# A change to a kernel

A Trainium2 kernel in raw Bass. Each change is traced through the code before it is run; then its result is given, and at the end why.

## The inputs

From the reference program:

~~~python
kernel_name = 'mk_gnn_preln_d4_gnn_r32_3cae65'
~~~

The reference program's inputs, by name, type and shape:

~~~text
x: float32 [3125, 128]
src: int32 [50000]
dst: int32 [50000]
edge_attr_64: float32 [50000, 64]
edge_weight: float32 [50000]
L0_gnn_fc_w: float32 [128, 128]
L0_gnn_fc_b: float32 [128]
L0_gnn_conv_w: float32 [2, 128, 128]
L0_gnn_conv_b: float32 [2, 128]
L0_gnn_bn_gamma: float32 [3, 128]
L0_gnn_bn_beta: float32 [3, 128]
L1_gnn_W_node: float32 [128, 128]
L1_gnn_W_edge: float32 [128, 64]
L1_gnn_a: float32 [4, 96]
L2_gnn_Wq: float32 [128, 128]
L2_gnn_bq: float32 [128]
L2_gnn_Wk: float32 [128, 128]
L2_gnn_bk: float32 [128]
L2_gnn_Wv: float32 [128, 128]
L2_gnn_bv: float32 [128]
L2_gnn_Wo: float32 [128, 128]
L2_gnn_bo: float32 [128]
L3_gnn_Wt: float32 [2, 128, 128]
L3_gnn_bt: float32 [2, 128]
L3_gnn_Wg: float32 [2, 128]
L3_gnn_bg: float32 [2]
~~~

## The kernel

This version passes the check below. Parts that the changes do not touch are left out, as marked.

~~~python
import concourse.bass as bass
from concourse import mybir
from contextlib import ExitStack
F32 = mybir.dt.float32
BF16 = mybir.dt.bfloat16
I32 = mybir.dt.int32
U32 = mybir.dt.uint32
ALU = mybir.AluOpType
ACT = mybir.ActivationFunctionType
AX = mybir.AxisListType.X
P = 128
D = 128
N = 3125
E = 50000
NB = (N + P - 1) // P
NP = NB * P
TAIL = N - (NB - 1) * P
LANES = 125
# ... lines 19 to 22 left out
TILES = (E // P + NB + 15) // 16 * 16
# ... lines 24 to 30 left out
REC = 8
R_SRC, R_DST, R_W, R_E = 0, 1, 2, 4
# ... lines 33 to 35 left out
EPS = 1e-5
# ... lines 37 to 89 left out
def there(g, before=GROUPS):
    return not isinstance(g, int) or 0 <= g < before
def gnn_kernel(nc, x, src, dst, edge_attr, edge_weight, fc_w, fc_b, conv_w, conv_b, bn_gamma, bn_beta,
               W_node, W_edge, a_vec, Wq, bq, Wk, bk, Wv, bv, Wo, bo, Wt, bt, Wg, bg, out):
    ctx = ExitStack()
    with ctx:
        def sb(name, shape, dt=F32):
            return ctx.enter_context(nc.sbuf_tensor(name, shape, dt))
        def sem(name):
            return ctx.enter_context(nc.semaphore(name))
# ... lines 100 to 111 left out
        X = sb("X", [P, NB, D])
        HN = sb("HN", [P, NB, D])
# ... lines 114 to 116 left out
        FT = pool2[:, 13104 - NP:13104]
# ... lines 118 to 122 left out
        QKV = big[:, 0:3 * NP].rearrange("p (b f) -> p b f", b=NB)
        ACC = sb("ACC", [P, NB * AW])
        acc3 = ACC[:, :].rearrange("p (b f) -> p b f", b=NB)
        M = sb("M", [P, NB * H])
        m3 = M[:, :].rearrange("p (b h) -> p b h", b=NB)
        stat = sb("stat", [P, 8, NB])
        lnst = M[:, 0:NB * 6].rearrange("p (b s) -> p b s", s=6)
# ... lines 130 to 135 stand in the diff
        edgetab = sb("edgetab", [P, 1678])
        etab = edgetab[:, 0:PAIRS * (P + 1) // 2].bitcast(BF16).rearrange("p (a e) -> p a e", e=P + 1)
        wraw = edgetab[:, 0:7 * D].rearrange("p (k d) -> p k d", d=D)
        lane_diag = edgetab[:, 7 * D:9 * D].bitcast(BF16).rearrange("p (t n) -> p t n", n=P)
# ... lines 140 to 142 left out
        wT = sb("wT", [P, 8, D])
# ... lines 144 to 149 left out
        bqkv = sb("bqkv", [P, 3, D])
# ... lines 151 to 208 left out
        last = sb("last", [P, TILES])
# ... lines 210 to 237 left out
        psum = ctx.enter_context(nc.psum_tensor("psum", [P, 4096], F32))
        bank = [psum[:, 512 * i:512 * (i + 1)] for i in range(8)]
# ... lines 240 to 278 left out
        s_rk = sem("s_rk")
        s_perm = sem("s_perm")
        s_sorted = sem("s_sorted")
        s_sign = sem("s_sign")
        s_recs = sem("s_recs")
# ... lines 284 to 289 stand in the diff
        s_ft = sem("s_ft")
        s_made = sem("s_made")
        s_zt = sem("s_zt")
        s_side = sem("s_side")
        s_side_read = sem("s_side_read")
# ... lines 295 to 308 left out
        s_qkv = sem("s_qkv")
        s_q = sem("s_q")
        s_kv = sem("s_kv")
# ... lines 312 to 363 left out
        s_dve = sem("s_dve")
# ... lines 365 to 375 left out
        T_CH = [(c, min(4, NB - 4 * c)) for c in range((NB + 3) // 4)]
        HALF = 4
        LNS = {0: 0, 3: 1, 4: 2, 6: 3}
# ... lines 379 to 394 left out
        CHUNKS = len(T_CH)
        def flow(*lanes):
            for slot in range(CHUNKS + max(lag for lag, _ in lanes)):
                for lag, work in lanes:
                    if 0 <= slot - lag < CHUNKS:
                        work(*T_CH[slot - lag])
# ... lines 401 to 403 left out
        def _(sp):
            sp.dma_start(e_dst[:, :], dst.rearrange("(p c) -> p c", p=LANES)).then_inc(s_load_e, 16)
            sp.dma_start(e_src[:, :], src.rearrange("(p c) -> p c", p=LANES)).then_inc(s_load_e, 16)
            sp.dma_start(e_w[:, :], edge_weight.rearrange("(p c) -> p c", p=LANES)).then_inc(s_load_e, 16)
            for k in range(2):
                sp.dma_start(wedge[:, k, :], W_edge).then_inc(s_load_a, 16)
            sp.wait_ge(s_abd0, 1)
# ... lines 411 to 414 left out
            for i in range(2):
                sp.dma_start(ea[:, i, :], ea_v[:, i * 1024:(i + 1) * 1024]).then_inc(s_ea[i], 16)
            sp.wait_ge(s_recdef, 1)
            sp.dma_start(rec_rows, recS[:, :, :].rearrange("p t r -> p (t r)")).then_inc(s_recinit, 16)
            sp.wait_ge(s_recinit, 16)
            sp.wait_ge(s_consts, 1)
            sp.dma_start(X[:, 0:NB - 1, :], x[0:(NB - 1) * P, :].rearrange("(b p) f -> p b f", p=P)).then_inc(s_load_x, 16)
            sp.dma_start(X[0:TAIL, NB - 1, :], x[(NB - 1) * P:N, :]).then_inc(s_load_x, 16)
            for k, v in enumerate([fc_b, conv_b[0], conv_b[1], bn_gamma[0], bn_gamma[1], bn_gamma[2],
                                   bn_beta[0], bn_beta[1], bn_beta[2]]):
                sp.dma_start(cols[:, k:k + 1], v.rearrange("(p o) -> p o", o=1)).then_inc(s_load_w, 16)
            for k, v in enumerate([bo, bt[0], bt[1], Wg[0], Wg[1]]):
                sp.dma_start(cols[:, 9 + k:10 + k], v.rearrange("(p o) -> p o", o=1)).then_inc(s_load_w, 16)
            for k, v in enumerate([bq, bk, bv]):
                sp.dma_start(bqkv[:, k, :], v.rearrange("(o f) -> o f", o=1).broadcast_to([P, D])).then_inc(s_load_w, 16)
            sp.dma_start(bgb[:, :], bg.rearrange("(o f) -> o f", o=1).broadcast_to([P, 2])).then_inc(s_load_w, 16)
            TABS = {0: TAB[:, :, 0:D], 1: TAB[:, :, 0:D], 2: TAB[:, :, 0:D + 4],
                    3: QKV[:, :, D:3 * D], 4: TAB[:, :, 0:D], 5: TAB[:, :, 0:D]}
            def store(to, of, landed, c, n):
                if n == 4:
                    sp.dma_start(to[c * 4 * P:(c + 1) * 4 * P, :].rearrange("(b p) f -> p b f", p=P), of[:, 4 * c:4 * c + 4, :]).then_inc(landed, 16)
                else:
                    sp.dma_start(to[c * 4 * P:N, :], of[0:TAIL, 4 * c, :]).then_inc(landed, 16)
            assert T_CH[-1] == (CHUNKS - 1, 1)
            for c, n in T_CH:
                sp.wait_ge(s_table, c + 1)
                store(tab_dram[0], TABS[0], s_stored[0], c, n)
            for r in range(3):
                sp.wait_ge(s_scat[r], 16 * G * ((COLS // G - 1 - r) // 3 + 1))
            sp.dma_start(recU[:, 0:EARLY, :].rearrange("p t r -> p (t r)"), rec_rows[:, 0:EARLY * REC]).then_inc(s_recf, 16)
            sp.dma_start(recU[:, EARLY:TILES, :].rearrange("p t r -> p (t r)"), rec_rows[:, EARLY * REC:TILES * REC]).then_inc(s_recl, 16)
            for k in range(1, len(PASSES)):
                for c, n in T_CH:
                    if k == 3:
                        sp.wait_ge(s_kv, 4 * c + n)
                    else:
                        sp.wait_ge(s_table, CHUNKS * (k if k < 3 else k - 1) + c + 1)
                    store(tab_dram[k], TABS[k], s_stored[k], c, n)
                if k == 1:
                    sp.wait_ge(s_dTc, 1)
                    tiles = dst_dram.rearrange("g (t e) -> (g t) e", e=P)
                    sp.dma_start(tiles[0:3 * P, :].rearrange("(c p) e -> p c e", p=P), dTb[:, 0:3, :]).then_inc(s_dst, 16)
                    sp.dma_start(tiles[3 * P:TILES, :], dTb[0:TILES - 3 * P, 3, :]).then_inc(s_dst, 16)
                    sp.wait_ge(s_dst, 32)
                if k in HEADS:
                    n0 = groups_before(k, ("part",))
                    for g in range(GROUPS):
                        if n0 or g >= 4:
                            sp.wait_ge(s_sq, n0 + g - 3)
                        sp.dma_start(dstb[:, g % 4, :, :].rearrange("p t n -> p (t n)"),
                                     dst_dram[g:g + 1, :].broadcast_to([P, G * P])).then_inc(s_dstb[g % 4], 16)
            for c, n in T_CH:
                sp.wait_ge(s_table, CHUNKS * (len(PASSES) - 1) + c + 1)
                store(out, X, s_out, c, n)
            sp.wait_ge(s_out, 16 * CHUNKS)
            for k in range(len(PASSES)):
                sp.wait_ge(s_stored[k], 16 * CHUNKS)
        @block.gpsimd
        def _(pool):
# ... lines 474 to 494 left out
            for k in range(len(PASSES)):
                pool.wait_ge(s_stored[k], 16 * CHUNKS)
# ... lines 497 to 518 left out
        def _(act):
            done = [0]
# ... lines 521 to 524 left out
            def link(ins):
                done[0] += 1
                ins.then_inc(s_act, 1)
                act.wait_ge(s_act, done[0])
            def positive(c, n):
                act.wait_ge(s_nodes, c + 1)
                f = FT[:, c * 512:c * 512 + n * P]
                nc.scalar.activation(f, f, ACT.Relu).then_inc(s_sum_in, 1)
            def spread_degrees(which, to):
# ... lines 534 to 536 left out
                for c, n in T_CH:
                    act.wait_ge(s_spread, CHUNKS * which + c + 1)
                    nc.scalar.activation(to[:, c * 512:c * 512 + n * P], bank[c % 2][:, 0:n * P], ACT.Copy).then_inc(s_spreadc, 1)
            def turned(stage, func=ACT.Copy):
                def work(c, n):
                    g = before(stage, c, TURNED)
                    act.wait_ge(s_turned, g + 1)
                    nc.scalar.activation(FT[:, c * 512:c * 512 + n * P], bank[g % 2][:, 0:n * P], func).then_inc(s_ft, 1)
                return work
            def made(stage, bias=None):
                def work(c, n):
                    g = before(stage, c, MADE)
                    act.wait_ge(s_made, g + 1)
                    to, of = ZT[:, c * 512:c * 512 + n * P], made_bank(stage, c)[:, 0:n * P]
                    if bias is None:
                        nc.scalar.activation(to, of, ACT.Copy).then_inc(s_zt, 1)
                    else:
                        nc.scalar.activation(to, of, ACT.Identity, bias=bias).then_inc(s_zt, 1)
                return work
            def gates(stage):
                def work(c, n):
                    g = before(stage, c, SIDE)
                    act.wait_ge(s_side, g + 1)
# ... lines 560 to 565 stand in the diff
            for i in range(NB - LOWER):
                if i >= 2:
                    act.wait_ge(s_cum, i - 1)
                nc.scalar.activation(signed[i % 2], e_blk[:, :], ACT.Sign, scale=-1.0, bias=mid[0:LANES, i:i + 1],
                                     accum_out=cum[:, i:i + 1]).then_inc(s_cum, 1)
# ... lines 571 to 593 left out
            def sort_records():
# ... lines 595 to 599 left out
                for i in steps(act, PAIRS):
                    for half in range(2):
# ... lines 602 to 607 left out
                        for j in range(G):
                            nc.scalar.activation(signs[:, half, j, :], bank[j // 4][:, (j % 4) * P:(j % 4 + 1) * P], ACT.Sign,
                                                 scale=-1.0, bias=key[:, bass.ds(G * g + j, 1)],
# ... lines 611 to 621 left out
            def root():
                answer(stat[:, 3, :], stat[:, 2, :], ACT.Sqrt)
            def part_pass(k):
# ... lines 625 to 628 left out
                def transposed(g, half, slot, loads):
# ... lines 630 to 634 left out
                    nc.scalar.activation(o, dstb[:, slot, :, :].rearrange("p t n -> p (t n)"), ACT.Square,
                                         scale=-1.0, bias=lane[:, 0:1]).then_inc(s_sq, 1)
                    act.wait_ge(s_sq, n0 + g + 1)
                    nc.scalar.activation(o, o, ACT.Relu, scale=-1.0, bias=ones[:, 0:1]).then_inc(s_oht, 1)
                def run_edges(p, which):
                    if p0 or there(p - 2):
                        act.wait_ge(s_full, p0 + p - 1)
                    nc.scalar.activation(rst2[:, which, :], etab[:, bass.ds(p, 1), :].rearrange("p a e -> p (a e)"), ACT.Copy).then_inc(s_rst, 1)
                def block_edges(p, which):
                    if p0 or there(p - 2):
                        act.wait_ge(s_ref, 5 * (p0 + p - 1))
                    nc.scalar.activation(newblk[:, which, 0:SLOTS * heads].rearrange("p (h t) -> p h t", t=SLOTS),
                                         mreset[:, bass.ds(SLOTS * p, SLOTS)].unsqueeze(1).to_broadcast([P, heads, SLOTS]), ACT.Copy).then_inc(s_newb, 1)
                def onehots(g, half):
# ... lines 649 to 651 left out
                    for j in range(G):
                        one = recS[:, bass.ds(G * g + j, 1), :].rearrange("p t r -> p (t r)")
                        nc.scalar.activation(OHF[:, half, j, :], iota[:, 0:P], ACT.Square, scale=-1.0,
                                             bias=one[:, R_DST:R_DST + 1]).then_inc(s_osq, 1)
                    act.wait_ge(s_osq, G * (n0 + g + 1))
                    o = OHF[:, half, :, :].rearrange("p t n -> p (t n)")
                    nc.scalar.activation(o, o, ACT.Relu, scale=-1.0, bias=ones[:, 0:1]).then_inc(s_ohf, 1)
                def exponents(p):
# ... lines 660 to 665 left out
                    for half in range(2):
# ... lines 667 to 671 left out
                        if k == 3:
                            nc.scalar.activation(to[:, :, sw + heads], last[:, bass.ds(2 * G * p + G * half, G)], ACT.Copy, scale=BIG).then_inc(s_mx, 1)
# ... lines 674 to 683 left out
                def factors(p, which):
# ... lines 685 to 688 left out
                    nc.scalar.activation(bank[6][:, 0:SLOTS * heads], factor[:, which, 0:SLOTS * heads], ACT.Exp).then_inc(s_factor, 1)
# ... lines 690 to 711 left out
                if k == 2:
                    act.wait_ge(s_kept, PAIRS)
                    for b0 in range(0, NB, G):
                        n = min(G, NB - b0)
                        _, lasts = nc.values_load_multi_w_load_instructions(
                            tlast_i[0:1, b0:b0 + n], engines=[act.engine], min_val=0, max_val=(PAIRS - 1) * 4 * SLOTS + SLOTS - 1,
                            skip_runtime_bounds_check_because="a block's last tile has a row of the table")
# ... lines 719 to 722 left out
            for c, n in enumerate([4, 3]):
                act.wait_ge(s_wt, c + 1)
                nc.scalar.activation(wT[:, 4 * c:4 * c + n, :].rearrange("p b f -> p (b f)"), bank[c][:, 0:n * P], ACT.Copy).then_inc(s_wtc, 1)
            root(); root()
            for layer in range(3):
                if layer == 0:
                    root()
                    flow((0, turned(0, ACT.Relu)), (1, only(0, root)), (1, made(0, cols[:, 0:1])))
                else:
                    flow((0, made(layer, cols[:, layer:layer + 1])))
                answer(bnv[:, 3:4], bnv[:, 2:3], ACT.Sqrt)
                act.wait_ge(s_bnv, layer + 1)
                for c, n in T_CH:
                    to = HT if layer == 0 else FT
                    nc.scalar.activation(to[:, c * 512:c * 512 + n * P], ZT[:, c * 512:c * 512 + n * P], ACT.Relu,
                                         scale=bnv[:, 5:6], bias=bnv[:, 6:7]).then_inc(s_relu, 1)
# ... lines 739 to 750 stand in the diff
            root()
            flow((0, turned(6, ACT.Relu)), (1, only(0, root)), (1, made(6, cols[:, 10:11])), (2, gates(6)))
            flow((0, positive), (2, made(7, cols[:, 11:12])), (3, gates(7)))
        @block.tensor
        def _(pe):
            def turn(stage):
                def work(c, n):
                    g = before(stage, c, TURNED)
                    if stage in LNS:
                        pe.wait_ge(s_normed, NB * LNS[stage] + 4 * c + n)
                    else:
                        pe.wait_ge(s_divided, c + 1)
                    if g >= 2:
                        pe.wait_ge(s_ft, g - 1)
                    for q in range(n):
                        last = nc.tensor.transpose(bank[g % 2][:, q * P:(q + 1) * P], HN[:, 4 * c + q, :], ident[:, :])
                    last.then_inc(s_turned, 1)
                return work
            def make(stage, w):
                def work(c, n):
                    g = before(stage, c, MADE)
                    if stage in (1, 2):
                        pe.wait_ge(s_weighted, before(stage, c, SUMS) + 1)
                    elif stage == 7:
                        pe.wait_ge(s_sum_in, c + 1)
                    else:
                        pe.wait_ge(s_ft, before(stage, c, TURNED) + 1)
                    if g >= 2:
                        pe.wait_ge(s_zt, g - 1)
                    nc.tensor.matmul(made_bank(stage, c)[:, 0:n * P], w, FT[:, c * 512:c * 512 + n * P], start=True, stop=True).then_inc(s_made, 1)
                return work
            def side(stage, of, column, width):
                def work(c, n):
                    g = before(stage, c, SIDE)
                    if stage == 3:
                        pe.wait_ge(s_ft, before(stage, c, TURNED) + 1)
                    else:
                        pe.wait_ge(s_zt, before(stage, c, MADE) + 1)
                    if g >= 2:
                        pe.wait_ge(s_side_read, g - 1)
                    if stage == 7 and c < 2:
                        pe.wait_ge(s_weighted, before(stage, 0, SUMS) + 4 + c)
                    for q in range(n):
                        last = nc.tensor.matmul(side_bank(stage, c)[:, q * width:(q + 1) * width], of[:, (4 * c + q) * P:(4 * c + q + 1) * P], column,
                                                start=True, stop=True)
                    last.then_inc(s_side, 1)
                return work
            def back(stage):
                def work(c, n):
                    g = before(stage, c, MADE)
                    if stage == 0:
                        pe.wait_ge(s_relu, c + 1)
                    elif stage < 3:
                        pe.wait_ge(s_hadd, CHUNKS * (stage - 1) + c + 1)
                    else:
                        pe.wait_ge(s_zt, g + 1)
                    if g >= 2:
                        pe.wait_ge(s_taken, g - 1)
                    if stage == 7 and c < 2:
                        pe.wait_ge(s_weighted, before(stage, 0, SUMS) + 2 + c)
                    of = HT if stage < 3 else ZT
                    for q in range(n):
                        last = nc.tensor.transpose(back_bank(stage, c)[:, q * P:(q + 1) * P], of[:, (4 * c + q) * P:(4 * c + q + 1) * P], ident[:, :])
                    last.then_inc(s_back, 1)
                return work
# ... lines 816 to 820 left out
            def spread_degrees(which):
                if which:
                    pe.wait_ge(s_sums, 3 * groups_before(len(PASSES), ("part",)))
                for c, n in T_CH:
                    g = CHUNKS * which + c
                    if c >= 2:
                        pe.wait_ge(s_spreadc, g - 1)
                    for q in range(n):
                        last = nc.tensor.matmul(bank[c % 2][:, q * P:(q + 1) * P], ident[0:NB, 4 * c + q:4 * c + q + 1].to_broadcast([NB, P]),
                                                degrees[:, which, :], start=True, stop=True)
                    last.then_inc(s_spread, 1)
                pe.wait_ge(s_spreadc, CHUNKS * (which + 1))
            def products(c, n):
                pe.wait_ge(s_ft, before(4, c, TURNED) + 1)
                for b in range(4 * c, 4 * c + n):
                    if b >= 4:
                        pe.wait_ge(s_q, b - 3)
                        pe.wait_ge(s_kv, b - 3)
                    nc.tensor.matmul(bank[4 + b % 4][:, 0:3 * D], FT[:, b * P:(b + 1) * P], wT[:, 1:4, :].rearrange("p a f -> p (a f)"),
                                     start=True, stop=True).then_inc(s_qkv, 1)
            def prefixes():
                pe.wait_ge(s_tot, LOWER + 1)
                nc.tensor.matmul(bank[6][:, 0:NB], tri[0:LANES, :], tot[:, :], start=True, stop=True)
                nc.tensor.matmul(bank[6][:, 32:32 + NB], ones[0:LANES, :], tot[:, :], start=True, stop=True).then_inc(s_pre, 1)
            pe.wait_ge(s_consts, 1)
            pe.wait_ge(s_load_a, 16 * 14)
            nc.tensor.matmul(bank[7][:, 0:4], wedge[:, :, :].rearrange("p a f -> p (a f)"), abd[:, 8:12], start=True, stop=True).then_inc(s_uemm, 1)
            pe.wait_ge(s_ue, 1)
            prefixes()
            def edge_transposes(g, half, buf):
                if there(g - 2):
                    pe.wait_ge(s_eaTc, g - 1)
                for j in range(4):
                    last = nc.tensor.transpose(bank[half][:, j * LANES:(j + 1) * LANES],
                                               ea[:, buf, half * 512 + j * P:half * 512 + (j + 1) * P], ident[0:LANES, 0:LANES])
                last.then_inc(s_eaT, 1)
            def edge_products(g, half):
# ... lines 858 to 860 left out
                for j in range(4):
                    last = nc.tensor.matmul(bank[2 + half][0:LANES, 8 * j:8 * j + 8],
                                            eaT[:, half, j * LANES:(j + 1) * LANES], ue2[:, :], start=True, stop=True)
                last.then_inc(s_es, 1)
# ... lines 865 to 872 left out
            for i in rounds(pe, COLS // G // 10):
                for r in range(5):
                    for step in range(4):
                        buf, kind = 4 * r + step, step % 2
                        pe.wait_ge(s_hoh, 2 * (20 * i + buf + 1))
                        for j in range(G):
                            first = isinstance(i, int) and i == 0 and buf < 2 and j == 0
                            final = isinstance(i, int) and i > 0 and buf >= 18 and j == G - 1
                            last = nc.tensor.matmul(bank[6 - 2 * kind][:, 64:64 + NB], ohlo[buf][:, j, :], ohhi[buf][:, j, :],
                                                    start=first, stop=final)
                    last.then_inc(s_hmm, 1)
            def sort_keys(g, half):
# ... lines 885 to 887 left out
                for q in range(2):
                    nc.tensor.matmul(bank[q][:, :], onesb[:, :], lane_diag[:, :, :].rearrange("p t n -> p (t n)"),
                                     start=True, stop=False)
                    last = nc.tensor.matmul(bank[q][:, :], c128b[:, :],
                                            dgb[:, half, 4 * q:4 * q + 4, :].rearrange("p t n -> p (t n)"), start=False, stop=True)
                last.then_inc(s_keyb, 1)
            def sort_products(g, half):
# ... lines 895 to 897 left out
                for j in range(G):
                    for part in range(3):
                        last = nc.tensor.matmul(bank[2][:, REC * j:REC * (j + 1)], permb[:, half, j, :],
                                                rec3[part][:, bass.ds(REC * (G * g + j), REC)], start=(part == 0), stop=(part == 2))
                last.then_inc(s_sorted, 1)
# ... lines 903 to 907 left out
            def edge_columns():
                pe.wait_ge(s_dcol, 1)
                for c in range(4):
                    n = min(P, TILES - P * c)
                    last = nc.tensor.transpose(bank[7][0:n, P * c:P * c + P], dcol[:, P * c:P * c + n], ident[:, :])
                last.then_inc(s_dT, 1)
# ... lines 914 to 926 left out
            def sum_pass(k):
                if k in IN_PSUM:
                    return long_pass(k)
                for i in steps(pe, ITERS):
                    for q in range(RING):
# ... lines 932 to 936 left out
                        for j in range(G):
                            last = nc.tensor.matmul(bank[4 + 2 * (q % 2) + j // 4][:, (j % 4) * P:(j % 4 + 1) * P],
                                                    rows[:, q, j, :], OH[:, q, j, :], start=True, stop=True)
                        last.then_inc(s_part, 1)
# ... lines 941 to 944 left out
            def long_pass(k):
# ... lines 946 to 953 left out
                for g, slot, i in eights(pe, 1):
# ... lines 955 to 957 left out
                    for j in range(G):
                        one, row = OH8[slot][:, j, :], rows8[slot][:, j, :]
                        last = nc.tensor.matmul(psum[:, bass.ds(vals[j] * P, P)],
                                                row if k in FLIPPED else one, one if k in FLIPPED else row, start=False, stop=False)
                    if isinstance(g, int) and g == GROUPS - 1:
                        for c, _ in T_CH:
                            last = nc.tensor.matmul(bank[c][:, 0:1], zero[0:1, 0:P], zero[0:1, 0:1], start=False, stop=True)
                    last.then_inc(s_part, 1)
# ... lines 966 to 1026 left out
            for c, n in enumerate([4, 3]):
                for q in range(n):
                    last = nc.tensor.transpose(bank[c][:, q * P:(q + 1) * P], wraw[:, 4 * c + q, :], ident[:, :])
                last.then_inc(s_wt, 1)
            nc.tensor.matmul(bank[7][:, 8:16], wraw[:, 0, :], abd[:, 0:8], start=True, stop=True).then_inc(s_uemm, 1)
            pe.wait_ge(s_wtc, 2)
            for layer in range(3):
                if layer == 0:
                    flow((0, turn(0)), (1, make(0, wfc[:, 0, :])))
                else:
                    flow((0, make(layer, wfc[:, layer, :])))
                flow((0, back(layer)))
                if layer == 0:
                    degree_rows()
                    spread_degrees(0)
                if layer < 2:
                    sum_pass(layer)
            flow((0, turn(3)), (1, make(3, wT[:, 0, :])), (1, side(3, FT, ust[:, :], 8)), (2, back(3)))
            pe.wait_ge(s_feat, 1)
            part_pass(2)
            flow((0, turn(4)), (1, products))
            pe.wait_ge(s_q, NB)
            pe.wait_ge(s_kv, NB)
            part_pass(3)
            spread_degrees(1)
            flow((0, turn(5)), (1, make(5, wT[:, 4, :])), (2, back(5)))
            flow((0, turn(6)), (1, make(6, wT[:, 5, :])), (2, side(6, ZT, cols[:, 12:13], 1)), (2, back(6)))
            sum_pass(4)
            flow((0, make(7, wT[:, 6, :])), (1, side(7, ZT, cols[:, 13:14], 1)), (1, back(7)))
            sum_pass(5)
        @block.vector
        def _(dve):
            done = [0]
            asked = [0]
            v = nc.vector
            def link(ins):
                done[0] += 1
                ins.then_inc(s_dve, 1)
                dve.wait_ge(s_dve, done[0])
            def queued(ins):
                done[0] += 1
                ins.then_inc(s_dve, 1)
# ... lines 1069 to 1074 left out
            dve.wait_ge(s_iota, 2)
            link(v.tensor_copy(iota[:, :], iota_i[:, :]))
            dve.sem_inc(s_iota, 1)
            link(v.tensor_copy(lane[:, :], lane_i[:, :]))
            link(v.tensor_scalar(ident[:, :], iota[:, 0:P], lane[:, 0:1], None, ALU.is_equal))
# ... lines 1080 to 1085 stand in the diff
            dve.sem_inc(s_consts, 1)
            dve.wait_ge(s_load_e, 48)
            link(v.tensor_single_scalar(e_int[:, :], e_dst[:, :], 7, ALU.arith_shift_right))
            link(v.tensor_copy(e_blk[:, :], e_int[:, :]))
            dve.sem_inc(s_blk, 1)
# ... lines 1091 to 1105 left out
            link(v.tensor_tensor(one_of[:, :, 1:SEG], e_blk[:, 0:FIRST].unsqueeze(1).to_broadcast([LANES, NB, FIRST]),
                                 iota[0:LANES, 0:NB].unsqueeze(2).to_broadcast([LANES, NB, FIRST]), ALU.is_equal))
# ... lines 1108 to 1185 left out
            for i in rounds(dve, COLS // G // 10):
                for r in range(5):
                    if there(i - 1):
                        dve.wait_ge(s_hmm, 5 * i + r - 4)
                    for both in range(2):
                        g = 10 * i + 2 * r + both
                        for kind, (blk, loc) in enumerate(((e_blk[:, :], rec[:, :, R_DST]), (e_sblk[:, :], e_sloc[:, :]))):
                            buf = 4 * r + 2 * both + kind
                            v.tensor_tensor(ohlo[buf], counting.unsqueeze(1).to_broadcast([LANES, G, P]),
                                            loc[:, bass.ds(G * g, G)].unsqueeze(2).to_broadcast([LANES, G, P]), ALU.is_equal).then_inc(s_hoh, 1)
                            v.tensor_tensor(ohhi[buf], counting[:, 0:NB].unsqueeze(1).to_broadcast([LANES, G, NB]),
                                            blk[:, bass.ds(G * g, G)].unsqueeze(2).to_broadcast([LANES, G, NB]), ALU.is_equal).then_inc(s_hoh, 1)
# ... lines 1198 to 1200 left out
            link(v.tensor_scalar(stat[:, 2, :], hist[:, 0, :], 1.0, None, ALU.max))
            ask()
            link(v.reciprocal(stat[:, 0, :], stat[:, 3, :]))
            link(v.tensor_scalar(stat[:, 1, :], hist[:, 0, :], 0.0, None, ALU.is_gt))
            link(v.tensor_tensor(dinv_in[:, :], stat[:, 0, :], stat[:, 1, :], ALU.mult))
            link(v.tensor_scalar(stat[:, 2, :], hist[:, 1, :], 1.0, None, ALU.max))
            ask()
            link(v.reciprocal(dinv_out[:, :], stat[:, 3, :]))
            dve.sem_inc(s_dinv, 1)
            def per_node(s):
                return s.unsqueeze(2).to_broadcast([P, NB, D])
            ft3 = FT[:, :].rearrange("p (b f) -> p b f", b=NB)
            def norm_stats(c, n):
                for b in range(4 * c, 4 * c + n):
                    queued(v.bn_stats(lnst[:, b, :], X[:, b, :]))
                dve.wait_ge(s_dve, done[0])
                for b in range(4 * c, 4 * c + n):
                    queued(v.bn_aggr(meanvar[:, b, :], lnst[:, b, :]))
                if c + 1 == HALF:
                    norm_ask(0, 4 * HALF)
                elif c + 1 == CHUNKS:
                    norm_ask(4 * HALF, NB)
                if c == HALF:
                    norm_answer(0, 4 * HALF)
                elif c + 1 == CHUNKS:
                    norm_answer(4 * HALF, NB)
            def norm_ask(lo, hi):
                dve.wait_ge(s_dve, done[0])
                link(v.tensor_scalar(stat[:, 2, lo:hi], meanvar[:, lo:hi, 1], EPS, None, ALU.add))
                dve.sem_inc(s_sq_in, 1)
                asked[0] += 1
            def norm_answer(lo, hi):
                dve.wait_ge(s_sq_out, asked[0])
# ... lines 1234 to 1239 stand in the diff
                g = before(stage, c, MADE)
                dve.wait_ge(s_back, g + 1)
                return back_bank(stage, c)[:, 0:n * P].rearrange("p (b f) -> p b f", b=n)
            def add_to_x(stage):
                def work(c, n):
# ... lines 1245 to 1251 stand in the diff
            def weighted_nodes(layer, c, n):
                if 4 * P * (c + 1) > NP - TILES * REC // 2:
                    dve.wait_ge(s_sorted, GROUPS)
                v.tensor_tensor(feature_chunk(FT, c, n), sums_of(layer - 1, c, n), chunk_of(HN, c, n), ALU.mult).then_inc(s_weighted, 1)
# ... lines 1256 to 1259 left out
            def table_by_degree(stage):
                def work(c, n):
                    of = turned_back(stage, c, n)
                    v.tensor_tensor(TAB[:, 4 * c:4 * c + n, 0:D], of, dinv_in[:, 4 * c:4 * c + n].unsqueeze(2).to_broadcast([P, n, D]),
                                    ALU.mult).then_inc(s_taken, 1)
                    dve.wait_ge(s_taken, before(stage, c, MADE) + 1)
                    dve.sem_inc(s_table, 1)
                return work
            def residual(layer):
                def work(c, n):
                    dve.wait_ge(s_relu, CHUNKS * layer + c + 1)
                    h = HT[:, c * 512:c * 512 + n * P]
                    v.tensor_tensor(h, h, FT[:, c * 512:c * 512 + n * P], ALU.add).then_inc(s_hadd, 1)
                return work
            def head_table(c, n):
# ... lines 1275 to 1283 left out
                dve.wait_ge(s_dve, done[0])
                dve.sem_inc(s_table, 1)
            def gated_table(stage):
                def work(c, n):
                    of = turned_back(stage, c, n)
                    g = before(stage, c, SIDE)
                    if stage == 7:
                        v.tensor_copy(chunk_of(HN, c, n), of).then_inc(s_gate_in, 1)
                    dve.wait_ge(s_side_read, g + 1)
                    v.tensor_tensor(stat[:, 7, 4 * c:4 * c + n], stat[:, 6, 4 * c:4 * c + n], dinv_out[:, 4 * c:4 * c + n], ALU.mult).then_inc(s_gate_out, 1)
                    dve.wait_ge(s_gate_out, g - CHUNKS + 1)
                    if stage == 7:
                        dve.wait_ge(s_gate_in, c + 1)
                    v.tensor_tensor(TAB[:, 4 * c:4 * c + n, 0:D], of, stat[:, 7, 4 * c:4 * c + n].unsqueeze(2).to_broadcast([P, n, D]),
                                    ALU.mult).then_inc(s_taken, 1)
                    dve.wait_ge(s_taken, before(stage, c, MADE) + 1)
                    dve.sem_inc(s_table, 1)
                return work
            def with_neighbours(c, n):
                for b in range(4 * c, 4 * c + n):
                    queued(v.scalar_tensor_tensor(HN[:, b, :], sums_of(5, c, n)[:, b - 4 * c, :], dinv_out[:, b:b + 1], HN[:, b, :], ALU.mult, ALU.add))
                dve.wait_ge(s_dve, done[0])
            def heads_divided(total, heads):
                w = D // heads
                def work(c, n):
                    return v.tensor_tensor(chunk_of(HN, c, n).rearrange("p b (h d) -> p b h d", h=heads), total[:, 4 * c:4 * c + n, :, 0:w],
                                           total[:, 4 * c:4 * c + n, :, w].unsqueeze(3).to_broadcast([P, n, heads, w]), ALU.mult)
# ... lines 1311 to 1324 left out
            def diagonals(g, half):
                if there(g - 2):
                    dve.wait_ge(s_keyb, g - 1)
                v.tensor_tensor(dgb[:, half, :, :], ident_p.unsqueeze(1).to_broadcast([P, G, P]),
                                recU[:, bass.ds(G * g, G), R_DST].unsqueeze(2).to_broadcast([P, G, P]), ALU.mult).then_inc(s_dg, 1)
            def permutations(g, half):
# ... lines 1331 to 1333 left out
                v.tensor_tensor(permb[:, half, :, :], iota2_p.unsqueeze(1).to_broadcast([P, G, P]),
                                sgnsum[:, half, :].unsqueeze(2).to_broadcast([P, G, P]), ALU.is_equal).then_inc(s_rk, 1)
# ... lines 1336 to 1341 left out
            def edge_columns():
# ... lines 1343 to 1349 left out
                dve.wait_ge(s_dve, done[0])
# ... lines 1351 to 1361 left out
            def long_pass(k):
                parts = groups_before(k, ("sum",))
                lanes = bank[7][:, 0:P]
                def prepare(g, slot, numbers):
# ... lines 1366 to 1372 left out
                    else:
                        v.tensor_tensor(OH8[slot], numbers.unsqueeze(1).to_broadcast([P, G, P]),
                                        recS[:, bass.ds(G * g, G), R_DST].unsqueeze(2).to_broadcast([P, G, P]), ALU.is_equal).then_inc(s_ohw, 1)
                if k > 1:
                    queued(v.tensor_copy(lanes, iota[:, 0:P]))
                dve.wait_ge(s_dve, done[0])
# ... lines 1379 to 1396 left out
            def sum_pass(k, weighted):
# ... lines 1398 to 1419 left out
                dve.wait_ge(s_stored[0], 16 * CHUNKS)
# ... lines 1421 to 1438 left out
            def part_pass(k):
# ... lines 1440 to 1478 left out
                def runs_forward(p, which):
# ... lines 1480 to 1482 left out
                    v.tensor_tensor_scan(fwd[:, :], rst2[:, which, 0:P], bank[3][:, 0:P], 0.0, ALU.add, ALU.max).then_inc(s_runs, 1)
# ... lines 1484 to 1502 left out
                def weigh(p, half, slot):
# ... lines 1504 to 1509 left out
                    v.tensor_tensor(heads_of(weighed[k][:, half, :, :], k)[:, :, :, 0:w], part.rearrange("p t (h d) -> p t h d", h=heads),
                                    ex.unsqueeze(3).to_broadcast([P, G, heads, w]), ALU.mult).then_inc(s_msg, 1)
# ... lines 1512 to 1547 left out
                def reference_floor(p, which):
                    n, size = p0 + p, SLOTS * heads
                    dve.wait_ge(s_ref, 5 * n + 4)
                    v.tensor_scalar(factor[:, which, 0:size], top[:, 0:size], -200.0, None, ALU.max).then_inc(s_ref, 1)
                    dve.wait_ge(s_ref, 5 * n + 5)
                    dve.sem_inc(s_farg, 1)
                def rescale(p, which, first):
# ... lines 1555 to 1562 left out
                    v.tensor_tensor(heads_of(own, k), heads_of(own, k),
                                    f[:, 1:SLOTS, :].unsqueeze(3).to_broadcast([P, 2 * G, heads, w + 1]), ALU.mult).then_inc(s_scale, 1)
                def add(p, which, tile, blk):
# ... lines 1566 to 1571 left out
                    v.tensor_tensor(acc, acc, sums[k][:, which, tile, 0:sw], ALU.add).then_inc(s_sum, 1)
# ... lines 1573 to 1654 left out
            for layer in range(3):
# ... lines 1656 to 1660 left out
                else:
                    dve.wait_ge(s_spreadc, CHUNKS)
                    flow((0, lambda c, n: weighted_nodes(layer, c, n)), (2, lambda c, n: sorted_rows() if layer == 1 and c == 2 else None), (3, channel_stats))
                dve.wait_ge(s_dve, done[0])
# ... lines 1665 to 1672 left out
                if layer == 0:
                    flow((0, table_by_degree(0)))
                elif layer == 1:
                    flow((0, residual(1)), (2, table_by_degree(1)))
                else:
                    flow((0, residual(2)), (2, add_to_x(2)))
                if layer < 2:
                    sum_pass(layer, True)
            flow((0, head_table))
# ... lines 1682 to 1684 left out
            link(v.tensor_scalar(stat[:, 0, :], hist[:, 0, :], -1.0, float(E), ALU.mult, ALU.add))
            link(v.tensor_tensor(stat[:, 4:8, :], stat[:, 4:8, :], stat[:, 0, :].unsqueeze(1).to_broadcast([P, 4, NB]), ALU.mult))
            link(v.tensor_tensor(total[:, :, :, 32], total[:, :, :, 32], stat[:, 4:8, :].rearrange("p h b -> p b h"), ALU.add))
            link(v.reciprocal(total[:, :, :, 32], total[:, :, :, 32]))
            divided = heads_divided(total, 4)
# ... lines 1690 to 1696 stand in the diff
                v.scalar_tensor_tensor(HN[:, b, :], bank[4 + b % 4][:, 0:D], 0.25, bqkv[:, 0, :], ALU.mult, ALU.add).then_inc(s_q, 1)
                v.tensor_tensor(QKV[:, b, D:3 * D], bank[4 + b % 4][:, D:3 * D], bqkv[:, 1:3, :].rearrange("p a f -> p (a f)"), ALU.add).then_inc(s_kv, 1)
            total = part_pass(3)
            link(v.tensor_scalar(total[:, :, :, 16], total[:, :, :, 16], 1.0e-30, None, ALU.max))
            link(v.reciprocal(total[:, :, :, 16], total[:, :, :, 16]))
            divided = heads_divided(total, 8)
            flow((0, lambda c, n: divided(c, n).then_inc(s_divided, 1)), (3, add_to_x(5)))
            flow((0, gated_table(6)))
            sum_pass(4, False)
            def next_nodes(c, n):
                to = feature_chunk(FT, c, n)
# ... lines 1708 to 1710 left out
            dve.wait_ge(s_spreadc, 2 * CHUNKS)
            flow((0, next_nodes), (4, gated_table(7)))
            sum_pass(5, False)
            def result(c, n):
                with_neighbours(c, n)
                link(v.scalar_tensor_tensor(chunk_of(X, c, n), chunk_of(HN, c, n), 0.0, chunk_of(X, c, n), ALU.max, ALU.add))
                dve.sem_inc(s_table, 1)
            flow((0, result))
# ... lines 1719 to 1737 left out
~~~

## The check

Each version is built for the chip and then run in the instruction-level simulator with its race detector on. The run must end, and the outputs must be finite and agree with the reference within bounds. A version can fail by a data race, a semaphore race, a deadlock, NaN or inf, wrong values, a read of memory that it has not written, or a refusal by the build. The simulator fills memory that was never written with NaN and refuses most reads of bytes that still belong to an earlier tile.

## Change 1, to the kernel above

~~~diff
--- before.py
+++ after.py
@@ -130,6 +130,7 @@
         meanvar = stat[:, 0:2, :].rearrange("p a b -> p (a b)").rearrange("p (b s) -> p b s", s=2)
         bnst = sb("bnst", [P, 7, 6])
         bnv = sb("bnv", [P, 8])
+        epsilon = sb("epsilon", [P, 1])
         hist = sb("hist", [P, 2, NB])
         dinv_in = sb("dinv_in", [P, NB])
         dinv_out = sb("dinv_out", [P, NB])
@@ -284,6 +285,9 @@
         s_wt = sem("s_wt")
         s_wtc = sem("s_wtc")
         s_normed = sem("s_normed")
+        s_var = sem("s_var")
+        s_root = sem("s_root")
+        s_shift = sem("s_shift")
         s_nodes = sem("s_nodes")
         s_divided = sem("s_divided")
         s_turned = sem("s_turned")
@@ -560,6 +564,18 @@
                     nc.scalar.activation(stat[:, 6, 4 * c:4 * c + n], side_bank(stage, c)[:, 0:n], ACT.Tanh,
                                          bias=bgb[:, stage - 6:stage - 5]).then_inc(s_side_read, 1)
                 return work
+            def rooted(stage):
+                def work(c, n):
+                    lo, hi = 4 * c, 4 * c + n
+                    act.wait_ge(s_var, NB * (LNS[stage] - 1) + hi)
+                    nc.scalar.activation(stat[:, 3, lo:hi], meanvar[:, lo:hi, 1], ACT.Sqrt, bias=epsilon[:, 0:1]).then_inc(s_root, 1)
+                return work
+            def scaled(stage):
+                def work(c, n):
+                    act.wait_ge(s_shift, CHUNKS * (LNS[stage] - 1) + c + 1)
+                    for b in range(4 * c, 4 * c + n):
+                        nc.scalar.activation(HN[:, b, :], X[:, b, :], ACT.Identity, scale=stat[:, 4, b:b + 1], bias=stat[:, 5, b:b + 1]).then_inc(s_normed, 1)
+                return work
             def only(chunk, work):
                 return lambda c, n: work() if c == chunk else None
             act.wait_ge(s_blk, 1)
@@ -739,12 +755,10 @@
                 if layer == 0:
                     spread_degrees(0, hn1)
                     sort_records()
-            root()
-            flow((0, turned(3, ACT.Relu)), (1, only(0, root)), (1, made(3)))
+            flow((0, rooted(3)), (1, scaled(3)), (2, turned(3, ACT.Relu)), (3, made(3)))
             part_pass(2)
             answer(stat[:, 4:8, :].rearrange("p h b -> p b h"), m3[:, :, 0:4], ACT.Exp, scale=-1.0)
-            root()
-            flow((0, turned(4, ACT.Relu)), (1, only(0, root)))
+            flow((0, rooted(4)), (1, scaled(4)), (2, turned(4, ACT.Relu)))
             part_pass(3)
             spread_degrees(1, HT)
             flow((0, turned(5)), (1, made(5, cols[:, 9:10])))
@@ -1080,6 +1094,7 @@
             link(v.tensor_scalar(tri[:, :], iota[:, 0:P], lane[:, 0:1], None, ALU.is_gt))
             link(v.memset(ones[:, :], 1.0))
             link(v.memset(ue2[:, :], 0.0))
+            link(v.memset(epsilon[:, :], EPS))
             link(v.memset(X[:, NB - 1, :], 0.0))
             link(v.tensor_scalar(mid[:, :], iota[:, LOWER - 1:NB - 1], 0.5, None, ALU.add))
             link(v.memset(cum[:, NB - LOWER:NB - LOWER + 1], float(COLS)))
@@ -1234,6 +1249,21 @@
                 link(v.reciprocal(stat[:, 4, lo:hi], stat[:, 3, lo:hi]))
                 for b in range(lo, hi):
                     v.tensor_scalar(HN[:, b, :], X[:, b, :], meanvar[:, b, 0:1], stat[:, 4, b:b + 1], ALU.subtract, ALU.mult).then_inc(s_normed, 1)
+            def inverse(which, c, n):
+                lo, hi = 4 * c, 4 * c + n
+                dve.wait_ge(s_root, CHUNKS * which + c + 1)
+                link(v.reciprocal(stat[:, 4, lo:hi], stat[:, 3, lo:hi]))
+                v.scalar_tensor_tensor(stat[:, 5, lo:hi], meanvar[:, lo:hi, 0], -1.0, stat[:, 4, lo:hi], ALU.mult, ALU.mult).then_inc(s_shift, 1)
+            def spread_of(which, c, n):
+                if c:
+                    inverse(which, c - 1, 4)
+                for b in range(4 * c, 4 * c + n):
+                    queued(v.bn_stats(lnst[:, b, :], X[:, b, :]))
+                dve.wait_ge(s_dve, done[0])
+                for b in range(4 * c, 4 * c + n):
+                    v.bn_aggr(meanvar[:, b, :], lnst[:, b, :]).then_inc(s_var, 1)
+                if c == CHUNKS - 1:
+                    inverse(which, c, n)
             def chunk_of(t, c, n):
                 return t[:, 4 * c:4 * c + n, :]
             def turned_back(stage, c, n):
@@ -1245,7 +1275,10 @@
                     of = turned_back(stage, c, n)
                     v.tensor_tensor(chunk_of(X, c, n), chunk_of(X, c, n), of, ALU.add).then_inc(s_taken, 1)
                     dve.wait_ge(s_taken, before(stage, c, MADE) + 1)
-                    norm_stats(c, n)
+                    if stage == 2:
+                        spread_of(0, c, n)
+                    else:
+                        norm_stats(c, n)
                 return work
             def feature_chunk(t, c, n):
                 return t[:, c * 512:c * 512 + n * P].rearrange("p (b f) -> p b f", b=n)
@@ -1690,7 +1723,7 @@
             def add_divided(c, n):
                 link(divided(c, n))
                 link(v.tensor_tensor(chunk_of(X, c, n), chunk_of(X, c, n), chunk_of(HN, c, n), ALU.add))
-                norm_stats(c, n)
+                spread_of(1, c, n)
             flow((0, add_divided))
             for b in range(NB):
                 dve.wait_ge(s_qkv, b + 1)
~~~

### Trace

1. The diff, hunk by hunk.
 - New SBUF tensor `epsilon` [P, 1] F32, 4 bytes a partition.
 - New semaphores `s_var`, `s_root`, `s_shift`.
 - ACT gains `rooted(stage)`: it reads `meanvar[:, lo:hi, 1]`, writes `stat[:, 3, lo:hi]`, waits `s_var`, increments `s_root`. It gains `scaled(stage)`: it reads X and `stat` rows 4 and 5, writes HN, waits `s_shift`, increments `s_normed`.
 - The ACT main stream for stages 3 and 4 drops `root()` and `only(0, root)`. It becomes flows with lanes rooted 0, scaled 1, turned 2, and made 3 for stage 3 only.
 - DVE sets `epsilon` by memset.
 - DVE gains `inverse` and `spread_of`.
 - `add_to_x` uses `spread_of(0, ...)` when `stage == 2`.
 - `add_divided` uses `spread_of(1, ...)`.

2. Constants. NB = (3125+127)//128 = 25. `T_CH` has CHUNKS = 7 entries: chunks 0 to 5 with n = 4 and chunk 6 with n = 1. `LNS` gives stage 3 index 1 and stage 4 index 2, so the new offsets `LNS[stage] - 1` are 0 and 1, the same as `which`.

3. Do the new counts agree? `s_var` rises by 25 a stage; `rooted(4)` chunk 0 waits 25+4 = 29 and chunk 6 waits 50. `s_root` rises by 7 a stage; `inverse(1, 6)` waits 14. `s_shift` is alike. `s_normed` keeps 25 a stage, so `NB * LNS[stage] + 4 * c + n` still fits. The increments move between DVE and ACT, but each ACT burst follows DVE work through `s_shift`, and stage 6's DVE burst follows stage 4 through the PE results. The counts close.

4. Do the asks still pair? Each `norm_stats` run makes two `norm_ask` calls. Two ACT roots go for stage 3 and two for stage 4, matching the two DVE runs removed. `add_to_x(5)` keeps `norm_stats`, and stage 6 keeps `root()` and `only(0, root)`. The pairing closes.

5. Is the arithmetic right, and are the operands legal? `rooted` gives sqrt(var + EPS). `inverse` forms 1/root, then mean * -1 * inverse. `scaled` gives x*inv - mean*inv, the same normal form as before. The Trainium skill's ScalarE page has ACTIVATE compute func(scale * in + bias) with per-partition pointer operands, which covers `scale=stat[:, 4, b:b + 1]`. `epsilon` is written under `link` before `s_consts` and long before any `s_var`. The reciprocal is linked before `stat[:, 4]` is read. Bank and memory: all new operands are SBUF.

6. Is HN or X overwritten too early? In `add_divided`, both the write of HN and the add that reads it are linked before `spread_of`, and `scaled(4)` waits for `s_shift` of that chunk. X is next written by `add_to_x(5)`, after part_pass(3). This closes.

7. Can stage 3 stall? DVE runs residual(2) at lag 0 and add_to_x(2) at lag 2. `spread_of(0, c)` starts by waiting for `rooted(3)` of chunk c-1. PE must end `flow((0, back(layer)))` before turn(3). back(2) chunk 6 has g = 20 and waits `s_taken` at 19, which is the add of chunk 4. That add needs `spread_of(0, 3)` finished, hence rooted(2), the first work of ACT slot 2. residual(6) stands ahead of add_to_x(4) in DVE slot 6, so back(2) ends.

8. Stage 3 continued. PE slot s runs turn(s), make(s-1), side(s-1), back(s-2). side(2) in PE slot 3 waits `s_side_read` for chunk 0. Only DVE's `head_table` can plausibly supply this; its lines are left out. It follows inverse(0, 6), so rooted(6) must be reached. ACT slots 0 to 5 end with scaled(4), turned(3), made(2). These need PE turn(3) and make(2), both ahead of side(2) in PE slot 3. back(0) in slot 2 waits `s_taken` at 20, the add of chunk 5, which needs only rooted(3). So ACT reaches rooted(6), and stage 3 gets through by the order inside PE slot 3.

9. The same question for stage 4: is there a PE wait that depends on the end of DVE's flow? PE runs `flow((0, turn(4)), (1, products))`. Its slots are:
 - slot 0: turn(0)
 - slot 1: turn(1), products(0), blocks 0 to 3, no `s_q` wait
 - slot 2: turn(2), products(1), blocks 4 to 7
 - slot 3: turn(3), products(2)
 In products, `if b >= 4: pe.wait_ge(s_q, b - 3)` and the same for `s_kv`, so block 4 waits for 1 on each.

10. Who increments `s_q`? The DVE loop `for b in range(NB)` with `.then_inc(s_q, 1)`. It stands after `flow((0, add_divided))`, so it begins only when all seven chunks of that flow are finished. The printed final waits `pe.wait_ge(s_q, NB)` and `pe.wait_ge(s_kv, NB)` agree with that loop as the only source.

11. What ends the DVE flow? Chunk 6 runs `spread_of(1, 6, 1)`. It first runs inverse(1, 5), then the statistics, then `if c == CHUNKS - 1: inverse(which, c, n)`, which waits `s_root` at 7+6+1 = 14. That is `rooted(4)` of chunk 6, in ACT slot 6.

12. Can ACT reach slot 6? Its slots for stage 4 run rooted(s), scaled(s-1), turned(s-2).
 - slot 2: rooted(2), scaled(1), turned(0); PE has turn(0)
 - slot 3: rooted(3), scaled(2), turned(1); PE has turn(1)
 - slot 4: rooted(4), scaled(3), turned(2); PE turn(2) is ahead of products(1), so it is available
 - slot 5: rooted(5), scaled(4), turned(3)
 turned(3) waits `s_turned` for PE's turn(3), in PE slot 3, behind products(1).

13. The cycle: PE at products(1), block 4, waits `s_q >= 1`. DVE cannot enter the `s_q` loop until inverse(1, 6) sees `s_root >= 14`. ACT cannot issue rooted(6) until turned(3) passes. turned(3) needs PE's turn(3), which sits behind products(1). Does a variation of timing break it? Each instruction is behind the next on its own queue in program order, so no schedule does. The old form escaped because the second root stood in ACT slot 1 and the normalising ran wholly on DVE, so DVE needed nothing from ACT beyond that slot.

14. The remaining place: `spread_degrees(1, HT)` and later stages come after this point and are not reached. No earlier fault appears on the printed lines; stage 3 and the counts close.

15. Weighing: the cycle of step 13 is certain and uses only printed waits. The kernel is forecast to stop in stage 4, with PE at the `s_q` wait, DVE at the `s_root` wait and ACT at the `s_turned` wait: a deadlock.

Verdict before the run: it deadlocks (chance of passing: 3 in 100).

### Result

The version deadlocked.

~~~text
DeadlockException: Deadlock detected!
simulate(): machine quiescent with 27 timeline(s) still parked — deadlock:
  core 0 I-11827: parked on SemWait { wait: SyncWait { sync_type: semaphore, id: 150, ant_name: Some("s_turned"), wait_mode: sem_ge_imm, wait_value: Some(18), wait_reg: None }, receive_overhead_ns: 8 }
  core 0 I-19417: parked on SemWait { wait: SyncWait { sync_type: semaphore, id: 171, ant_name: Some("s_q"), wait_mode: sem_ge_imm, wait_value: Some(1), wait_reg: None }, receive_overhead_ns: 12 }
  core 0 I-248: parked on SemWait { wait: SyncWait { sync_type: semaphore, id: 172, ant_name: Some("s_kv"), wait_mode: sem_ge_imm, wait_value: Some(4), wait_reg: None }, receive_overhead_ns: 0 }
  core 0 I-32152: parked on SemWait { wait: SyncWait { sync_type: semaphore, id: 146, ant_name: Some("s_root"), wait_mode: sem_ge_imm, wait_value: Some(14), wait_reg: None }, receive_overhead_ns: 7 }
[cut]
~~~

## Trying a fix

Step 13 found the cycle. `s_turned` at 18 is ACT's `turned` for chunk 3 of stage 4, `s_q` at 1 PE's block 4, `s_root` at 14 DVE's last `inverse`; SP's `s_kv` at 4 follows. A repair must put ACT's `rooted` chunk 6 before `turned` chunk 3.

~~~diff
--- before.py
+++ after.py
@@ -759,5 +759,5 @@
             part_pass(2)
             answer(stat[:, 4:8, :].rearrange("p h b -> p b h"), m3[:, :, 0:4], ACT.Exp, scale=-1.0)
-            flow((0, rooted(4)), (1, scaled(4)), (2, turned(4, ACT.Relu)))
+            flow((0, rooted(4)), (1, scaled(4)), (4, turned(4, ACT.Relu)))
             part_pass(3)
             spread_degrees(1, HT)
~~~

At lag 4, chunk 3 is turned in slot 7, after `rooted` chunk 6. The turns of chunks 0 to 2 need only PE work ahead of `products` chunk 1, so DVE reaches its `s_q` loop. No count or space changes. The remaining risk is a race or a wait in left-out lines after stage 4, which the deadlock hid; the printed chains there look ordered. Chance of passing: 87 in 100.

The patched version passed the check.

The run confirms that lag 4 closes the cycle and that nothing after stage 4 fails the check; no chip ran it. The patch cures the fault with one slot more than needed: at lag 3, slot 6 already issues `rooted` before `turned(3)`. It also puts ACT's copies of the turned chunks 0 to 2 behind more of the roots in ACT's queue. "A repair must put" is false: lag 3 on PE's `products` would also free `turn(3)`.

## Why change 1 failed

The deciding rule comes from the code: each engine passes its waits in program order, and a wait needs an increment that is not queued behind it. Before the change DVE normalised by itself and needed ACT only for roots that stood ahead of the turns fed late. A chip would hang too: the Trainium skill's page on debugging hangs lists unsatisfiable semaphore waits.

The trace in hindsight. The forecast was right. Step 13 decided it, built on steps 9 to 12, which hold. Recounted: `s_taken` 19 and 20 in steps 7 and 8 are the adds of chunks 4 and 5. Step 8 rested partly on a guess about the left-out lines of `head_table`. The result settles stage 3: the run got to stage 4, so the order inside PE slot 3 does let it through. The patched version also passes the stages after the stop, which the failing version never reached.

To carry over. When work moves from one engine into a software-pipelined flow on another, unroll the slots of each engine and find the first wait on the consumer that is fed only after the whole flow ends; check that the lags or the buffers let the flow's last chunk be reached first.
